# A change to a kernel

A Trainium2 kernel in raw Bass. Each change is traced through the code before it is run; then its result is given, and at the end why.

## The inputs

The reference program's inputs, by name, type and shape:

~~~text
x: float32 [8, 2048, 128]
adj: int32 [2048, 2048]
L0_gnn_W: float32 [128, 128]
L0_gnn_a: float32 [256, 1]
L0_gnn_node_weights: float32 [2048]
L0_gnn_node_bias: float32 [2048]
L0_gnn_ln_gamma: float32 [128]
L0_gnn_ln_beta: float32 [128]
L1_gnn_W_q: float32 [128, 128]
L1_gnn_W_k: float32 [128, 128]
L1_gnn_W_v: float32 [128, 128]
L1_gnn_W_o: float32 [128, 128]
L1_gnn_b_o: float32 [128]
L2_gnn_W_self: float32 [128, 128]
L2_gnn_b_self: float32 [128]
L2_gnn_W_neigh: float32 [128, 128]
L2_gnn_b_neigh: float32 [128]
L3_gnn_W: float32 [128, 128]
L3_gnn_a: float32 [256, 1]
~~~

## The kernel

This version passes the check below. Parts that the changes do not touch are left out, as marked.

~~~python
from contextlib import ExitStack
import concourse.bass as bass
from concourse import mybir
ALU = mybir.AluOpType
ACT = mybir.ActivationFunctionType
AX = mybir.AxisListType
F32 = mybir.dt.float32
F16 = mybir.dt.float16
BF16 = mybir.dt.bfloat16
I32 = mybir.dt.int32
P = 128
B = 8
N = 2048
F = 128
T = N // P
HEADS = 4
HD = F // HEADS
BANK = 512
CH = N // BANK
# ... lines 20 to 23 left out
class Scope:
# ... lines 25 to 27 left out
    def sb(self, name, shape, dtype=F32):
        return self.stack.enter_context(self.nc.sbuf_tensor(f"{self.name}_{name}", shape, dtype))
    def ps(self, name, shape, dtype=F32):
        return self.stack.enter_context(self.nc.psum_tensor(f"{self.name}_{name}", shape, dtype))
    def sem(self, name):
        sem = self.nc.alloc_semaphore(name=f"{self.name}_{name}")
        self.used_sems.append(sem)
        return sem
# ... lines 36 to 45 left out
def norm_stats(nc, dve, st, tmp, done, base):
# ... lines 47 to 49 left out
    nc.vector.tensor_tensor(ssq, st[:, :, 2], st[:, :, 5], ALU.add).then_inc(done, 1)
    dve.wait_ge(done, base + 2)
    nc.vector.scalar_tensor_tensor(out=diff, in0=diff, scalar=0.25, in1=diff,
                                   op0=ALU.mult, op1=ALU.mult).then_inc(done, 1)
    dve.wait_ge(done, base + 3)
    nc.vector.tensor_scalar(ssq, ssq, 1.0 / F, LN_EPS, ALU.mult, ALU.add).then_inc(done, 1)
    dve.wait_ge(done, base + 5)
    nc.vector.tensor_tensor(var, ssq, diff, ALU.add).then_inc(done, 1)
def norm_shift(nc, dve, tmp, rstd, shift, done, rooted, roots):
    dve.wait_ge(rooted, roots)
    nc.vector.scalar_tensor_tensor(out=shift, in0=tmp[:, 0, :], scalar=-0.5, in1=rstd,
                                   op0=ALU.mult, op1=ALU.mult).then_inc(done, 1)
# ... lines 62 to 64 left out
NORM_STEPS = 7
def masks_and_nodes0(nc, io, keep):
    E = F + 2
    THREES = [range(t, min(t + 3, T)) for t in range(0, T, 3)]
    TH = len(THREES)
    with ExitStack() as stack:
        s = Scope(nc, stack, "p0")
        adj_in = s.sb("adj_in", [P, 2, N], I32)
# ... lines 73 to 81 stand in the diff
        gamma = s.sb("gamma", [P, F])
        beta = s.sb("beta", [P, F])
# ... lines 84 to 86 left out
        ba = s.sb("ba", [P, 2])
        ba_sum = s.sb("ba_sum", [P, 1])
# ... lines 89 to 97 stand in the diff
        rstd_x, shift_x = s.sb("rstd_x", [P, T]), s.sb("shift_x", [P, T])
        rstd_h = s.sb("rstd_h", [P, T])
        own = s.sb("own", [P, T])
        minus_half = s.sb("minus_half", [P, T])
        mt_ps = s.ps("mt_ps", [P, 2, T, P], BF16)
        tp_ps = s.ps("tp_ps", [P, 2, BANK])
        pj_ps = s.ps("pj_ps", [P, 2, BANK])
        weights_in, consts_ready, ident_ready = s.sem("weights_in"), s.sem("consts_ready"), s.sem("ident_ready")
        adj_loaded, x_loaded = [s.sem(f"adj_loaded{k}") for k in range(2)], [s.sem(f"x_loaded{k}") for k in range(2)]
# ... lines 107 to 114 stand in the diff
        projected, h0_kept, h1_ready = s.sem("projected"), s.sem("h0_kept"), s.sem("h1_ready")
        gamma_done, h_ready, h_stored = s.sem("gamma_done"), s.sem("h_ready"), s.sem("h_stored")
        own_done, scores_kept = s.sem("own_done"), s.sem("scores_kept")
        block = s.block()
        CHAIN = NORM_STEPS + 1
        CHAIN_H = 5
        def batches(eng, turn):
            turn(0, 0, 0)
            with eng.Fori(0, B // 2 - 1) as i:
                turn(2 * i + 1, 1, i)
                turn(2 * i + 2, 0, i + 1)
            turn(B - 1, 1, B // 2 - 1)
        def last(b):
# ... lines 128 to 133 stand in the diff
                sp.dma_start(flat(x[k][:]), node_tiles(io["x"], b)).then_inc(x_loaded[k], 16)
            def load_adj(b, k):
                rows = io["adj"].rearrange("(p t) j -> p t j", t=T)[:, bass.ds(2 * b + k, 1), :]
                sp.dma_start(adj_in[:, k, :], rows.rearrange("p one j -> p (one j)")).then_inc(adj_loaded[k], 16)
            def store_mbias(b, k):
                sp.wait_ge(mbias_ready, 2 * b + k + 1)
                sp.dma_start(io["mask_bias"][bass.ds((2 * b + k) * P, P), :], mbias[:, k, :]).then_inc(mbias_stored[k], 16)
# ... lines 141 to 214 stand in the diff
                                        ALU.mult, ALU.add).then_inc(mbias_ready, 1)
            def stats_x(b, k, half):
                dve.wait_ge(x_loaded[k], 16 * (half + 1))
                for t in range(T):
                    ins = nc.vector.bn_stats(st_x[:, t, :], x[k][:, t, :])
                ins.then_inc(chain_x, 1)
                dve.wait_ge(chain_x, b * CHAIN + 1)
# ... lines 222 to 233 stand in the diff
                nc.vector.tensor_tensor(ssq, st_h[:, :, 2], st_h[:, :, 5], ALU.add).then_inc(chain_h, 1)
                dve.wait_ge(chain_h, base + 3)
                nc.vector.tensor_scalar(ssq, ssq, 1.0 / F, LN_EPS, ALU.mult, ALU.add).then_inc(chain_h, 1)
# ... lines 237 to 246 stand in the diff
                                        ALU.add).then_inc(scores_kept, 1)
            def affine(b):
                dve.wait_ge(h1_ready, b + 1)
                nc.vector.tensor_tensor(h1[:], h1[:], gamma[:].unsqueeze(1).to_broadcast([P, T, F]), ALU.mult).then_inc(gamma_done, 1)
                dve.wait_ge(gamma_done, b + 1)
                dve.wait_ge(h_stored, 16 * b)
                nc.vector.tensor_tensor(h[:, :, 0:F], h1[:], beta[:].unsqueeze(1).to_broadcast([P, T, F]), ALU.add).then_inc(h_ready, 1)
            def prepare():
                dve.wait_ge(weights_in, 16 * 7)
                nc.vector.tensor_reduce(w_mean[:], w_in[:], AX.X, ALU.add).then_inc(prepared, 1)
                nc.vector.tensor_tensor(ga[:], a12[:], gamma[:].unsqueeze(1).to_broadcast([P, 2, F]), ALU.mult).then_inc(prepared, 1)
                for k in range(2):
                    nc.vector.tensor_tensor_reduce(out=products[:, k, :], in0=a12[:, k, :], in1=beta[:], scale=1.0, scalar=0.0,
                                                   op0=ALU.mult, op1=ALU.add, accum_out=ba[:, k:k + 1]).then_inc(prepared, 1)
                dve.wait_ge(prepared, 4)
                nc.vector.tensor_scalar(w_mean[:], w_mean[:], 1.0 / F, None, ALU.mult).then_inc(prepared, 1)
                nc.vector.tensor_tensor(ba_sum[:], ba[:, 0:1], ba[:, 1:2], ALU.add).then_inc(prepared, 1)
                dve.wait_ge(prepared, 6)
                nc.vector.tensor_scalar(w[:, 0:F], w_in[:], w_mean[:, 0:1], None, ALU.subtract).then_inc(w_ready, 1)
                dve.wait_ge(w_ready, 1)
                for k in range(2):
# ... lines 268 to 339 stand in the diff
            act.wait_ge(weights_in, 16 * 7)
            nc.scalar.activation(nw1[:], nw[:], ACT.Identity, bias=1.0).then_inc(nw1_ready, 1)
            act.wait_ge(nw1_ready, 1)
            act.wait_ge(ident_ready, 2)
# ... lines 344 to 351 stand in the diff
                pe.wait_ge(m01_ready, 2 * b + k + 1)
                pe.wait_ge(mt_kept, 2 * b + k + 1)
# ... lines 354 to 365 stand in the diff
                pe.wait_ge(hT_kept, CH * b + THREES[n][-1] // 4 + 3)
                pe.wait_ge(h0_kept, TH * b + n + 1)
                for k, t in enumerate(THREES[n]):
# ... lines 369 to 394 stand in the diff
            batches(pe, turn)
def row_shifts(nc, io, keep, name, first):
    CENTRE, HEAD = 0.65, 0.35
    with ExitStack() as stack:
# ... lines 399 to 402 left out
        ones = s.sb("ones", [2 * B, P])
# ... lines 404 to 406 left out
        own = s.sb("own", [P, B, T])
        other = s.sb("other", [P, B, T])
# ... lines 409 to 414 stand in the diff
        ones_ready, ext_done, ext_turned, diag_done, spread = (s.sem("ones_ready"), s.sem("ext_done"), s.sem("ext_turned"),
                                                               s.sem("diag_done"), s.sem("spread"))
        span_done, exponents, factors = s.sem("span_done"), s.sem("exponents"), s.sem("factors")
        rows_turned, rows_kept, rows_stored = s.sem("rows_turned"), s.sem("rows_kept"), s.sem("rows_stored")
        block = s.block()
        s1, s2 = keep["s1"], keep["s2"]
        by_batch = [P, B, T]
# ... lines 422 to 427 stand in the diff
            nc.vector.tensor_reduce(ext[:, B:2 * B], s2[:], AX.X, ALU.min, negate=True).then_inc(ext_done, 1)
            dve.wait_ge(ext_turned, 1)
            nc.vector.tensor_reduce(ext_col[:], ext_ps[:], AX.X, ALU.max).then_inc(diag_done, 1)
            dve.wait_ge(diag_done, 1)
            nc.vector.tensor_scalar(ext_diag[:], keep["ident"][0:2 * B, 0:2 * B], ext_col[:, 0:1], None, ALU.mult).then_inc(diag_done, 1)
            dve.wait_ge(spread, 1)
            nc.vector.tensor_copy(ext_all[:], all_ps[:]).then_inc(span_done, 1)
            dve.wait_ge(span_done, 1)
            top = ext_all[:, 0:B].unsqueeze(2).to_broadcast(by_batch)
            nc.vector.tensor_tensor(span[:], ext_all[:, 0:B], ext_all[:, B:2 * B], ALU.add).then_inc(span_done, 1)
            nc.vector.tensor_tensor(own[:], s1[:], top, ALU.add).then_inc(span_done, 1)
            nc.vector.tensor_tensor(other[:], s2[:], top, ALU.subtract).then_inc(span_done, 1)
            dve.wait_ge(span_done, 3)
            nc.vector.tensor_scalar(low[:], span[:], -CENTRE, None, ALU.mult).then_inc(span_done, 1)
            nc.vector.tensor_scalar(high[:], span[:], HEAD, None, ALU.mult).then_inc(span_done, 1)
            nc.vector.scalar_tensor_tensor(out=own[:], in0=own[:], scalar=0.0, in1=span[:].unsqueeze(2).to_broadcast(by_batch),
                                           op0=ALU.max, op1=ALU.min).then_inc(span_done, 1)
            dve.wait_ge(span_done, 7)
            nc.vector.scalar_tensor_tensor(out=own_e[:], in0=own[:], scalar=1.0 - SLOPE, in1=low[:].unsqueeze(2).to_broadcast(by_batch),
                                           op0=ALU.mult, op1=ALU.add).then_inc(exponents, 1)
# ... lines 448 to 460 stand in the diff
            nc.scalar.activation(factor[:], own_e[:], ACT.Exp).then_inc(factors, 1)
            act.wait_ge(exponents, 2)
# ... lines 463 to 466 left out
        def _(pe):
            pe.wait_ge(ext_done, 2)
            nc.tensor.transpose(ext_ps[:], ext[:], keep["ident"][:]).then_inc(ext_turned, 1)
            pe.wait_ge(ones_ready, 1)
            pe.wait_ge(diag_done, 2)
# ... lines 472 to 477 stand in the diff
            sp.dma_start(io["u_rows"].rearrange("b (t p) -> (b t) p", p=P), rows[:]).then_inc(rows_stored, 16)
            sp.wait_ge(rows_stored, 16)
def gat_attention(nc, io, keep, name, x_in, x_out, residual_elu):
    HALF = N // 2
    IT = HALF // P
    STEPS = 4 * T
    PB = 4
    FIN = (10, 12, 14)
    STAGES = 3 if residual_elu else 1
    with ExitStack() as stack:
# ... lines 488 to 498 left out
        acc = s.ps("acc", [P, 2, 3, BANK])
# ... lines 500 to 539 left out
        def _(dve):
            def stored_before(half, stores):
                dve.wait_ge(o_stored[1 - half], 16 * stores)
            def finish(k, half, n, stores, loads):
# ... lines 544 to 552 left out
                for it in range(IT):
                    add = h[:, k, half * IT + it, 0:F] if residual_elu else x[:, k, half * IT + it, :]
                    last = nc.vector.scalar_tensor_tensor(out=(y if residual_elu else o)[:, it, :], in0=tile(half, it)[:, 0:F],
# ... lines 556 to 647 left out
        hn = s.sb("hn", [P, T, F])
# ... lines 649 to 657 left out
        tp_ps = s.ps("tp_ps", [P, 2, BANK])
        qk_ps = s.ps("qk_ps", [P, 4, BANK])
        v_ps = s.ps("v_ps", [P, 2, BANK])
        weights_in, consts_ready, x_loaded = s.sem("weights_in"), s.sem("consts_ready"), [s.sem(f"x_loaded{k}") for k in range(2)]
# ... lines 662 to 666 left out
        CHAIN = NORM_STEPS + 1
# ... lines 668 to 690 left out
            def first():
                load(0, 0)
                load(1, 1)
                for buf, m in ((wqk[0], "L1_gnn_W_q"), (wqk[1], "L1_gnn_W_k"), (wv, "L1_gnn_W_v")):
                    sp.dma_start(buf[:], io[m][:]).then_inc(weights_in, 16)
            def turn(b, k, i):
                if not last_two(i):
                    sp.wait_ge(normed, CH * (b + 1))
                    load(b + 2, k)
                store(b, k, i)
# ... lines 701 to 734 left out
            def first():
                stats(0, 0, 0)
                shifts(0)
            def turn(b, k, i, more=True):
                if more:
                    stats(b + 1, 1 - k, i + k)
                dve.wait_ge(stored[k], 80 * i)
                split(b, k, i, 0)
                if more:
                    shifts(b + 1)
                for q in range(1, CH):
                    split(b, k, i, q)
# ... lines 747 to 757 left out
            def first():
                for q in range(CH):
                    norm(0, 0, q)
            def keep_hT(b, q):
                act.wait_ge(turned, CH * b + q + 1)
                nc.scalar.copy(hT[:, q * BANK:(q + 1) * BANK], tp_ps[:, q % 2, :]).then_inc(hT_kept, 1)
            def turn(b, k, i, more=True):
                act.wait_ge(stored[k], 80 * i)
                keep_hT(b, 0)
                for q in range(CH):
                    if q + 1 < CH:
                        keep_hT(b, q + 1)
                    if q >= 1 and more:
                        norm(b + 1, 1 - k, q - 1)
                    for a in range(2):
                        c = 2 * q + a
                        act.wait_ge(qk_done, QK * b + c + 1)
                        nc.scalar.copy(hi[k][a][:, q * BANK:(q + 1) * BANK], qk_ps[:, c % 4, :]).then_inc(hi_done, 1)
                if more:
                    norm(b + 1, 1 - k, CH - 1)
# ... lines 778 to 781 left out
            def turn_nodes(b, q):
                pe.wait_ge(normed, CH * b + q + 1)
                pe.wait_ge(hT_kept, CH * b + q + 1)
                for t in range(4 * q, 4 * q + 4):
                    mm = nc.tensor.transpose(tp_ps[:, q % 2, (t % 4) * P:(t % 4 + 1) * P], hn[:, t, :], keep["ident"][:])
                mm.then_inc(turned, 1)
# ... lines 788 to 806 left out
def head_attention(nc, io, keep):
    SCALE = float(HD) ** -0.5
    K = 3 * HD
    STEPS = CH * T
    BODY = 2 * STEPS
    CHUNKS = 2 * CH
    RT = T // CH
    UNITS = RT * CH
    TURN = UNITS // 4
    SLOTS = UNITS + 1
    PB, LAG = 4, 3
    SB, MB = 2, 2
    mine = [g for g in range(BODY) if g % 4 == 1]
    with ExitStack() as stack:
# ... lines 821 to 834 left out
        qk_loaded, v_loaded = [s.sem(f"qk_loaded{u}") for u in range(2)], [s.sem(f"v_loaded{u}") for u in range(2)]
# ... lines 836 to 853 left out
        LOADS = 16 * 12
        def target(c):
            return (c + 2) // CHUNKS, (c + 2) % CHUNKS // CH, (c + 2) % CH
        def slots(first):
            return list(range(-1, UNITS)) if first else [*range(TURN), -1, *range(TURN, UNITS)]
        def of_step(jt):
            return [k for k, n in enumerate(slots(False)) if (TURN if n < 0 else n) == jt]
# ... lines 861 to 870 left out
        def _(sp):
# ... lines 872 to 879 left out
            def store(b, c):
                sp.wait_ge(o_kept, 2 * CH * b + c + 1 + 2)
                u, rows = c // CH, slice(c % CH * BANK, (c % CH + 1) * BANK)
# ... lines 883 to 888 left out
            with sp.Fori(0, B) as b:
                following = (b + 1) % B
# ... lines 891 to 911 left out
        def _(pe):
            def slot(k, chunk, u, c, first=False):
# ... lines 914 to 919 left out
                if n < 0:
                    mm = nc.tensor.transpose(mx_ps[0:2 * RT, buf, 0, 0:P], mrow[:], keep["ident"][:])
                else:
                    t, kc = RT * c + n // CH, n % CH
                    for a in range(2):
                        hi = slice(a * HD, (a + 1) * HD)
                        mm = nc.tensor.matmul(mx_ps[:, buf, a, :], qs[u][a][hi, t * P:(t + 1) * P], ks[u][a][hi, kc * BANK:(kc + 1) * BANK],
                                              start=True, stop=True)
                mm.then_inc(mx_scored, 1)
            def weigh(g, i):
                u, c, jt = g // STEPS, g // T, g % T
                if jt == 0:
# ... lines 932 to 938 left out
                for a in range(2):
                    mm = nc.tensor.matmul(o_ps[2 * HD * a:2 * HD * a + HD + 1, c % 2, :], v[u][:, jt, a, :], w[:, g % PB, a, :],
                                          start=(jt == 0), stop=(jt == T - 1))
                mm.then_inc(weighed, 1)
            pe.sem_inc(weighed, PB)
            pe.sem_inc(mx_scored, 1)
            pe.wait_ge(qk_loaded[0], LOADS)
            for chunk in range(2):
                for k in range(SLOTS):
                    slot(k, chunk, 0, chunk, chunk == 0)
            pe.wait_ge(units_ready, 4)
            with pe.Fori(0, B) as i:
# ... lines 951 to 956 stand in the diff
                        n = 2 * g + a
# ... lines 958 to 968 stand in the diff
                        slot(k, CHUNKS * i + g // T + 2, tu, tc)
# ... lines 970 to 972 left out
        def _(dve):
            def slot(k, chunk, c, parity, masks, first=False):
                n, buf = slots(first)[k], ring(k, c % 2)
                if n < 0 and first:
                    return
                due = SLOTS * chunk + k + 1
                if n < 0:
                    dve.wait_ge(mx_scored, due)
                    dve.wait_ge(shift_stored, 16 * (chunk - 1))
                    nc.vector.tensor_scalar(mshift[:], mx_ps[0:2 * RT, buf, 0, 0:P], -1.0 / SHIFT_UNIT, None,
                                            ALU.mult).then_inc(shift_ready, 1)
                    dve.wait_ge(shift_ready, chunk)
                    dve.sem_inc(mx_taken, 1)
                else:
                    if not isinstance(due, int):
# ... lines 988 to 991 left out
                    for a in range(2):
                        last = nc.vector.tensor_tensor_reduce(out=mx_ps[:, buf, a, :], in0=mx_ps[:, buf, a, :],
                                                              in1=mbias[:, t, kc * BANK:(kc + 1) * BANK], scale=1.0, scalar=-3.0e38,
                                                              op0=ALU.add, op1=ALU.max,
                                                              accum_out=mx[:, parity, a * RT + n // CH, kc:kc + 1])
# ... lines 997 to 1000 left out
            def mask(g, i):
                if g in mine:
                    c, jt = g // T % CH, g % T
                    dve.wait_ge(exp_done, 2 * (BODY * i + g + 1) + SB)
                    nc.vector.tensor_tensor(w[:, g % PB], w[:, g % PB],
                                            keep["mask_t"][:, jt, c * BANK:(c + 1) * BANK].unsqueeze(1).to_broadcast([P, 2, BANK]),
                                            ALU.mult).then_inc(masked_dve, 1)
# ... lines 1008 to 1022 left out
        def _(act):
            def keep_rows(c, i):
                act.wait_ge(weighed, BODY * i + (c + 1) * T + PB)
                act.wait_ge(o_stored[c % 2], 64 * (CH * i + c // 2))
                for a in range(2):
                    rows = slice(2 * HD * a, 2 * HD * a + HD + 1)
                    ins = nc.scalar.copy(oe[rows, c % 2, :], o_ps[rows, c % 2, :])
# ... lines 1030 to 1043 left out
        def _(pool):
            with pool.Fori(0, B) as i:
                for g in range(BODY):
                    if g in mine:
                        continue
                    c, jt = g // T % CH, g % T
# ... lines 1050 to 1053 left out
def nodes2(nc, io, keep):
    GB = 4
    with ExitStack() as stack:
# ... lines 1057 to 1064 left out
        hn = s.sb("hn", [P, T, F])
        hT = s.sb("hT", [P, N])
        g = s.sb("g", [P, T, 2, F], F16)
        own = s.sb("own", [P, T, F])
# ... lines 1069 to 1071 left out
        bias = s.sb("bias", [P, T, F])
# ... lines 1073 to 1076 left out
        tp_ps = s.ps("tp_ps", [P, 2, BANK])
        g_ps = s.ps("g_ps", [P, GB, 2, 2 * F])
        weights_in, consts_ready, sel_ready, bias_ready = (s.sem("weights_in"), s.sem("consts_ready"), s.sem("sel_ready"),
                                                           s.sem("bias_ready"))
# ... lines 1081 to 1084 left out
        g_done, hi_done, lo_done, own_done = s.sem("g_done"), s.sem("hi_done"), s.sem("lo_done"), s.sem("own_done")
# ... lines 1086 to 1088 left out
        CHAIN = NORM_STEPS + 1
# ... lines 1090 to 1141 left out
            def first(b):
                pool.wait_ge(x1_loaded, 16 * (b + 1))
                pool.wait_ge(x2_done, CH * b)
                nc.gpsimd.tensor_tensor(x1b[:], x1[:], bo[:].unsqueeze(1).to_broadcast([P, T, F]), ALU.add).then_inc(x1b_done, 1)
# ... lines 1146 to 1189 left out
                last = nc.vector.scalar_tensor_tensor(out=bias[:, t, :], in0=bn[:], scalar=keep["has_deg"][:, t:t + 1], in1=bs[:],
                                                      op0=ALU.mult, op1=ALU.add)
# ... lines 1192 to 1206 left out
            def first(b):
                act.wait_ge(chain, (b + 1) * CHAIN)
                act.wait_ge(turned, CH * b)
                for t in range(T):
                    last = nc.scalar.activation(hn[:, t, :], x2[:, t, :], ACT.Relu, bias=shift[:, t:t + 1], scale=rstd[:, t:t + 1])
                last.then_inc(normed, 1)
            def keep_hT(b, q):
                act.wait_ge(turned, CH * b + q + 1)
                nc.scalar.copy(hT[:, q * BANK:(q + 1) * BANK], tp_ps[:, q % 2, :]).then_inc(hT_kept, 1)
# ... lines 1216 to 1241 left out
            def first(b):
                for q in range(CH):
                    pe.wait_ge(divided, CH * b + min(q + 3, CH))
                    pe.wait_ge(x2_done, CH * b + max(q - 1, 0))
                    for t in range(4 * q, 4 * q + 4):
                        mm = nc.tensor.matmul(ry_ps[:, q % 2, (t % 4) * P:(t % 4 + 1) * P], ot[:, t * P:(t + 1) * P], wo[:],
                                              start=True, stop=True)
                    mm.then_inc(y_done, 1)
            def turn_nodes(b, q):
                pe.wait_ge(hT_kept, CH * b + q + 1)
                for t in range(4 * q, 4 * q + 4):
                    mm = nc.tensor.transpose(tp_ps[:, q % 2, (t % 4) * P:(t % 4 + 1) * P], hn[:, t, :], keep["ident"][:])
                mm.then_inc(turned, 1)
# ... lines 1255 to 1275 left out
def neighbours(nc, io, keep):
    SLOTS = 4
    with ExitStack() as stack:
        s = Scope(nc, stack, "p3")
        g = s.sb("g", [P, 2, T, 2 * F], F16)
        own = s.sb("own", [P, 2, T, F])
# ... lines 1282 to 1284 left out
        hn = s.sb("hn", [P, T, F])
# ... lines 1286 to 1295 left out
        tp_ps = s.ps("tp_ps", [P, 2, BANK])
        h_ps = s.ps("h_ps", [P, 2, BANK])
        THREES = [range(t, min(t + 3, T)) for t in range(0, T, 3)]
        TH = len(THREES)
        weights_in, consts_ready, wa_done, w_ready = s.sem("weights_in"), s.sem("consts_ready"), s.sem("wa_done"), s.sem("w_ready")
# ... lines 1301 to 1304 left out
        h_done, h_kept, scores_kept, h_stored = s.sem("h_done"), s.sem("h_kept"), s.sem("scores_kept"), s.sem("h_stored")
        block = s.block()
        CHAIN = NORM_STEPS + 1
# ... lines 1308 to 1344 left out
            def first(b, tiles):
                dve.wait_ge(own_loaded, 16 * (b + 1))
                for t in tiles:
                    dve.wait_ge(summed, T * b + t + 1)
                    nc.vector.scalar_tensor_tensor(out=part[:, t, :], in0=sum_ps[:, t % SLOTS, 0:F], scalar=keep["rdeg"][:, t:t + 1],
                                                   in1=of(own, b)[:, 0, t, :], op0=ALU.mult, op1=ALU.add).then_inc(part_done, 1)
                    dve.wait_ge(part_done, T * b + t + 1)
                    nc.vector.scalar_tensor_tensor(out=part[:, t, :], in0=sum_ps[:, t % SLOTS, F:2 * F], scalar=keep["rdeg"][:, t:t + 1],
                                                   in1=part[:, t, :], op0=ALU.mult, op1=ALU.add).then_inc(used, 1)
# ... lines 1354 to 1380 left out
            def scores(b):
                dve.wait_ge(h_kept, TH * (b + 1))
                for k, m in enumerate(("s1", "s2")):
                    nc.vector.tensor_copy(keep[m][:, bass.ds(b, 1), :], dots[:, :, k:k + 1].rearrange("p t one -> p one t")).then_inc(scores_kept, 1)
# ... lines 1385 to 1418 left out
            def first(b, tiles):
                pe.wait_ge(g_loaded, 16 * (b + 1))
                for it in tiles:
                    pe.wait_ge(used, T * b + it + 1)
                    for jt in range(T):
                        mm = nc.tensor.matmul(sum_ps[:, it % SLOTS, 0:2 * F], keep["mask_t"][:, jt, it * P:(it + 1) * P],
                                              of(g, b)[:, 0, jt, :], start=(jt == 0), stop=(jt == T - 1))
                    mm.then_inc(summed, 1)
            def turn_nodes(b, qs):
                pe.wait_ge(normed, b + 1)
                for q in qs:
                    pe.wait_ge(hT_kept, CH * b + q + 1)
                    for t in range(4 * q, 4 * q + 4):
                        mm = nc.tensor.transpose(tp_ps[:, q % 2, (t % 4) * P:(t % 4 + 1) * P], hn[:, t, :], keep["ident"][:])
                    mm.then_inc(turned, 1)
# ... lines 1434 to 1463 left out
        io[name] = nc.dram_tensor(name, shape, dtype, kind="Internal").ap()
    with ExitStack() as stack:
        s = Scope(nc, stack, "keep")
        keep = {"mask_t": s.sb("mask_t", [P, T, N], BF16), "ident": s.sb("ident", [P, P]),
                "ident16": s.sb("ident16", [P, P], BF16)}
        for name in ("s1", "s2", "u", "v", "s2_08", "s2_02"):
            keep[name] = s.sb(name, [P, B, T])
        keep["rdeg"], keep["has_deg"] = s.sb("rdeg", [P, T]), s.sb("has_deg", [P, T])
# ... lines 1472 to 1496 left out
    arrays, io = {}, {}
    for name, a in laid.items():
        arrays[f"in_{name}"] = a = _np.ascontiguousarray(a)
        io[name] = nc.dram_tensor(f"in_{name}", a.shape, _mybir.dt.from_np(a.dtype), kind="ExternalInput").ap()
# ... lines 1501 to 1504 left out
~~~

## The check

Each version is built for the chip and then run in the instruction-level simulator with its race detector on. The run must end, and the outputs must be finite and agree with the reference within bounds. A version can fail by a data race, a semaphore race, a deadlock, NaN or inf, wrong values, a read of memory that it has not written, or a refusal by the build. The simulator fills memory that was never written with NaN and refuses most reads of bytes that still belong to an earlier tile.

## Change 1, to the kernel above

~~~diff
--- before.py
+++ after.py
@@ -73,9 +73,9 @@
         m01 = s.sb("m01", [P, 2, N], BF16)
         mbias = s.sb("mbias", [P, 2, N], BF16)
         x = [s.sb(f"x{k}", [P, T, F]) for k in range(2)]
-        hn = s.sb("hn", [P, T, F])
+        hn = [s.sb(f"hn{k}", [P, T, F]) for k in range(2)]
         hT = s.sb("hT", [P, N])
-        h0 = s.sb("h0", [P, T, E])
+        h0 = [s.sb(f"h0{k}", [P, T, E]) for k in range(2)]
         h1 = s.sb("h1", [P, T, F])
         h = s.sb("h", [P, T, F + 1])
         w_in, w_mean, w = s.sb("w_in", [P, F]), s.sb("w_mean", [P, 1]), s.sb("w", [P, E])
@@ -89,9 +89,13 @@
         nw = s.sb("nw", [P, T])
         nw1 = s.sb("nw1", [P, T])
         nb = s.sb("nb", [P, T])
-        nb_rows = s.sb("nb_rows", [T, P])
-        nb_spread = s.sb("nb_spread", [T, T, P])
-        ones = s.sb("ones", [T, P])
+        nb_left = s.sb("nb_left", [P, T])
+        nb_part = s.sb("nb_part", [P, 2, T], BF16)
+        nb_parts = s.sb("nb_parts", [P, 3, 32])
+        nb_rows = s.sb("nb_rows", [96, P])
+        tile_of = s.sb("tile_of", [96, T])
+        nb_spread = s.sb("nb_spread", [96, T, P], BF16)
+        ones = s.sb("ones", [96, P], BF16)
         scale = s.sb("scale", [P, T, P])
         st_x, st_h = s.sb("st_x", [P, T, 6]), s.sb("st_h", [P, T, 6])
         tmp_x, tmp_h = s.sb("tmp_x", [P, 4, T]), s.sb("tmp_h", [P, 4, T])
@@ -107,8 +111,8 @@
         m01_ready, mbias_ready = s.sem("m01_ready"), s.sem("mbias_ready")
         mbias_stored = [s.sem(f"mbias_stored{k}") for k in range(2)]
         mt_turned, mt_kept = s.sem("mt_turned"), s.sem("mt_kept")
-        nw1_ready, scale_ready, nb_turned, nb_kept, nb_ready = (s.sem("nw1_ready"), s.sem("scale_ready"), s.sem("nb_turned"),
-                                                                s.sem("nb_kept"), s.sem("nb_ready"))
+        nw1_ready, scale_ready, nb_split, nb_turned, nb_kept, nb_ready = (s.sem("nw1_ready"), s.sem("scale_ready"), s.sem("nb_split"),
+                                                                          s.sem("nb_turned"), s.sem("nb_kept"), s.sem("nb_ready"))
         prepared, w_ready = s.sem("prepared"), s.sem("w_ready")
         chain_x, rooted_x, chain_h, rooted_h = s.sem("chain_x"), s.sem("rooted_x"), s.sem("chain_h"), s.sem("rooted_h")
         x_normed, h_turned, hT_kept = s.sem("x_normed"), s.sem("h_turned"), s.sem("hT_kept")
@@ -128,6 +132,8 @@
             return isinstance(b, int) and b == B - 1
         def first(b):
             return isinstance(b, int) and b == 0
+        def late(b):
+            return isinstance(b, int) and b >= B - 2
         @block.sync
         def _(sp):
             def load_x(b, k):
@@ -141,74 +147,79 @@
             def store_h(b):
                 sp.wait_ge(h_ready, b + 1)
                 sp.dma_start(io["h_nodes"][bass.ds(b, 1)].rearrange("one p t f -> p (one t f)"), flat(h[:])).then_inc(h_stored, 16)
-            def following(b, k):
-                sp.wait_ge(x_normed, b + 1)
-                load_x(b + 2, k)
+            def load_masks(b):
                 for a in range(2):
-                    sp.wait_ge(m01_ready, 2 * (b + 1) + a + 1)
-                    load_adj(b + 2, a)
-                    store_mbias(b + 1, a)
+                    sp.wait_ge(m01_ready, 2 * (b - 1) + a + 1)
+                    load_adj(b, a)
+                    store_mbias(b - 1, a)
+            def turn(b, k, half):
+                if not isinstance(b, int) or b < B - 3:
+                    sp.wait_ge(x_normed, CH * (b + 2))
+                    load_x(b + 3, 1 - k)
+                if not late(b):
+                    load_masks(b + 2)
+                if not first(b):
+                    store_h(b - 1)
             load_x(0, 0)
             sp.dma_start(nw[:], io["L0_gnn_node_weights"][:]).then_inc(weights_in, 16)
             sp.dma_start(nb[:], io["L0_gnn_node_bias"][:]).then_inc(weights_in, 16)
             load_adj(0, 0)
+            sp.dma_start(w_in[:], io["L0_gnn_W"][:]).then_inc(weights_in, 16)
+            load_x(1, 1)
             load_adj(0, 1)
-            sp.dma_start(w_in[:], io["L0_gnn_W"][:]).then_inc(weights_in, 16)
             sp.dma_start(gamma[:], io["L0_gnn_ln_gamma"][0:1, :].partition_broadcast(P)).then_inc(weights_in, 16)
             sp.dma_start(beta[:], io["L0_gnn_ln_beta"][0:1, :].partition_broadcast(P)).then_inc(weights_in, 16)
             for k in range(2):
                 sp.dma_start(a12[:, k, :], io["L0_gnn_a"][k:k + 1, :].partition_broadcast(P)).then_inc(weights_in, 16)
-            load_x(1, 1)
-            for a in range(2):
-                sp.wait_ge(m01_ready, a + 1)
-                load_adj(1, a)
-                store_mbias(0, a)
-            following(0, 0)
+            load_masks(1)
+            sp.wait_ge(x_normed, CH)
+            load_x(2, 0)
+            turn(0, 0, 0)
             with sp.Fori(0, B // 2 - 2) as i:
-                following(2 * i + 1, 1)
-                store_h(2 * i)
-                following(2 * i + 2, 0)
-                store_h(2 * i + 1)
-            following(B - 3, 1)
-            store_h(B - 4)
+                turn(2 * i + 1, 1, i)
+                turn(2 * i + 2, 0, i + 1)
+            for b in range(B - 3, B):
+                turn(b, b % 2, b // 2)
             for a in range(2):
                 store_mbias(B - 1, a)
-            for b in range(B - 3, B):
-                store_h(b)
+            store_h(B - 1)
             for k in range(2):
                 sp.wait_ge(mbias_stored[k], 16 * B)
             sp.wait_ge(h_stored, 16 * B)
         @block.gpsimd
         def _(pool):
             def root_x(b):
-                pool.wait_ge(x_normed, b)
+                pool.wait_ge(x_normed, CH * b)
                 norm_root(nc, pool, tmp_x, minus_half[:], rstd_x[:], chain_x, b * CHAIN + NORM_STEPS, rooted_x)
             def root_h(b):
                 pool.wait_ge(h1_ready, b)
                 norm_root(nc, pool, tmp_h, minus_half[:], rstd_h[:], chain_h, (b + 1) * CHAIN_H, rooted_h)
             def turn(b, k, half):
-                if not last(b):
-                    root_x(b + 1)
-                root_h(b)
+                if not first(b):
+                    root_h(b - 1)
+                if not late(b):
+                    root_x(b + 2)
             nc.gpsimd.memset(minus_half[:], -0.5).then_inc(consts_ready, 1)
             nc.gpsimd.memset(keep["ident"][:], 0.0).then_inc(consts_ready, 1)
             nc.gpsimd.memset(keep["ident16"][:], 0.0).then_inc(consts_ready, 1)
             nc.gpsimd.memset(h[:, :, F:F + 1], 1.0).then_inc(consts_ready, 1)
             nc.gpsimd.memset(ones[:], 1.0).then_inc(consts_ready, 1)
-            pool.wait_ge(consts_ready, 5)
+            nc.gpsimd.memset(nb_parts[:], 0.0).then_inc(consts_ready, 1)
+            pool.wait_ge(consts_ready, 6)
             for m in (keep["ident"], keep["ident16"]):
                 nc.gpsimd.affine_select(out=m[:], in_=m[:], compare_op=ALU.not_equal, fill=1.0, base=0,
                                         pattern=[[-1, P]], channel_multiplier=1).then_inc(ident_ready, 1)
             root_x(0)
+            root_x(1)
             batches(pool, turn)
+            root_h(B - 1)
         @block.vector
         def _(dve):
             def mask(b, k):
                 dve.wait_ge(adj_loaded[k], 16 * (b + 1))
                 dve.wait_ge(mt_turned, 2 * b + k + 1)
                 nc.vector.tensor_scalar(m01[:, k, :].rearrange("p (t q) -> p t q", q=P),
-                                        adj_in[:, k, :].rearrange("p (q t) -> p t q", t=T), 0, 0.0, ALU.is_gt, ALU.add,
-                                        accum_out=keep["rdeg"][:, bass.ds(2 * b + k, 1)]).then_inc(m01_ready, 1)
+                                        adj_in[:, k, :].rearrange("p (q t) -> p t q", t=T), 0, None, ALU.is_gt).then_inc(m01_ready, 1)
                 dve.wait_ge(m01_ready, 2 * b + k + 1)
                 dve.wait_ge(mbias_stored[k], 16 * b)
                 nc.vector.tensor_scalar(mbias[:, k, :], m01[:, k, :], MASKED, -MASKED,
@@ -222,12 +233,12 @@
                 norm_stats(nc, dve, st_x, tmp_x, chain_x, b * CHAIN + 1)
             def shift_of_x(b):
                 norm_shift(nc, dve, tmp_x, rstd_x[:], shift_x[:], chain_x, rooted_x, b + 1)
-            def stats_h(b):
+            def stats_h(b, k):
                 base = b * CHAIN_H
                 square, ssq, var = tmp_h[:, 0, :], tmp_h[:, 1, :], tmp_h[:, 3, :]
                 dve.wait_ge(h0_kept, TH * (b + 1) + 2)
                 for t in range(T):
-                    ins = nc.vector.bn_stats(st_h[:, t, :], h0[:, t, 0:F])
+                    ins = nc.vector.bn_stats(st_h[:, t, :], h0[k][:, t, 0:F])
                 ins.then_inc(chain_h, 1)
                 dve.wait_ge(chain_h, base + 1)
                 nc.vector.tensor_tensor(square, st_h[:, :, 1], st_h[:, :, 1], ALU.mult).then_inc(chain_h, 1)
@@ -237,10 +248,10 @@
                 dve.wait_ge(chain_h, base + 4)
                 dve.wait_ge(rooted_h, b)
                 nc.vector.tensor_tensor(var, ssq, square, ALU.add).then_inc(chain_h, 1)
-            def scores(b):
+            def scores(b, k):
                 dve.wait_ge(rooted_h, b + 1)
-                nc.vector.tensor_tensor(own[:], h0[:, :, F], rstd_h[:], ALU.mult).then_inc(own_done, 1)
-                nc.vector.tensor_tensor(keep["s2"][:, bass.ds(b, 1), :].rearrange("p one t -> p (one t)"), h0[:, :, F + 1], rstd_h[:],
+                nc.vector.tensor_tensor(own[:], h0[k][:, :, F], rstd_h[:], ALU.mult).then_inc(own_done, 1)
+                nc.vector.tensor_tensor(keep["s2"][:, bass.ds(b, 1), :].rearrange("p one t -> p (one t)"), h0[k][:, :, F + 1], rstd_h[:],
                                         ALU.mult).then_inc(scores_kept, 1)
                 dve.wait_ge(own_done, b + 1)
                 nc.vector.tensor_scalar(keep["s1"][:, bass.ds(b, 1), :].rearrange("p one t -> p (one t)"), own[:], ba_sum[:, 0:1], None,
@@ -268,72 +279,102 @@
                     nc.vector.tensor_tensor_reduce(out=products[:, k, :], in0=w[:, 0:F], in1=ga[:, k, :], scale=1.0, scalar=0.0,
                                                    op0=ALU.mult, op1=ALU.add, accum_out=w[:, F + k:F + k + 1]).then_inc(w_ready, 1)
                 dve.wait_ge(nb_turned, 1)
-                nc.vector.tensor_copy(nb_rows[:], tp_ps[0:T, 0, 0:P]).then_inc(nb_kept, 1)
+                nc.vector.tensor_copy(nb_rows[:], tp_ps[0:96, 0, 0:P]).then_inc(nb_kept, 1)
                 dve.wait_ge(nb_kept, 1)
-                nc.vector.tensor_tensor(nb_spread[:], nb_rows[:].unsqueeze(1).to_broadcast([T, T, P]),
-                                        keep["ident"][0:T, 0:T].unsqueeze(2).to_broadcast([T, T, P]), ALU.mult).then_inc(nb_ready, 1)
+                nc.vector.tensor_tensor(nb_spread[:], nb_rows[:].unsqueeze(1).to_broadcast([96, T, P]),
+                                        tile_of[:].unsqueeze(2).to_broadcast([96, T, P]), ALU.mult).then_inc(nb_ready, 1)
+            def split_nb():
+                dve.wait_ge(weights_in, 16 * 7)
+                dve.wait_ge(consts_ready, 6)
+                dve.wait_ge(ident_ready, 2)
+                nc.vector.tensor_copy(nb_part[:, 0, :], nb[:]).then_inc(nb_split, 1)
+                nc.vector.tensor_tensor(tile_of[:], keep["ident"][0:96, 0:T], keep["ident"][0:96, 32:32 + T], ALU.add).then_inc(nb_split, 1)
+                dve.wait_ge(nb_split, 2)
+                nc.vector.tensor_tensor(nb_left[:], nb[:], nb_part[:, 0, :], ALU.subtract).then_inc(nb_split, 1)
+                nc.vector.tensor_tensor(tile_of[:], tile_of[:], keep["ident"][0:96, 64:64 + T], ALU.add).then_inc(nb_split, 1)
+                nc.vector.tensor_copy(nb_parts[:, 0, 0:T], nb_part[:, 0, :]).then_inc(nb_split, 1)
+                dve.wait_ge(nb_split, 5)
+                nc.vector.tensor_copy(nb_part[:, 1, :], nb_left[:]).then_inc(nb_split, 1)
+                dve.wait_ge(nb_split, 6)
+                nc.vector.tensor_copy(nb_parts[:, 1, 0:T], nb_part[:, 1, :]).then_inc(nb_split, 1)
+                nc.vector.tensor_tensor(nb_parts[:, 2, 0:T], nb_left[:], nb_part[:, 1, :], ALU.subtract).then_inc(nb_split, 1)
             def turn(b, k, half):
+                if not first(b):
+                    stats_h(b - 1, 1 - k)
                 if not last(b):
                     mask(b + 1, 0)
-                    stats_x(b + 1, 1 - k, half + k)
-                stats_h(b)
+                if not late(b):
+                    stats_x(b + 2, k, half + 1)
                 if not last(b):
-                    shift_of_x(b + 1)
                     mask(b + 1, 1)
-                scores(b)
+                if not first(b):
+                    scores(b - 1, 1 - k)
+                if not late(b):
+                    shift_of_x(b + 2)
                 if not first(b):
                     affine(b - 1)
             stats_x(0, 0, 0)
             mask(0, 0)
             shift_of_x(0)
+            stats_x(1, 1, 0)
+            split_nb()
+            mask(0, 1)
             prepare()
-            mask(0, 1)
+            shift_of_x(1)
             batches(dve, turn)
+            stats_h(B - 1, 1)
+            scores(B - 1, 1)
             affine(B - 1)
         @block.scalar
         def _(act):
             def keep_mask(b, k):
                 act.wait_ge(mt_turned, 2 * b + k + 3)
                 nc.scalar.activation(keep["mask_t"][:, :, bass.ds((2 * b + k) * P, P)], mt_ps[:, k], ACT.Copy).then_inc(mt_kept, 1)
-            def norm_x(b, k):
-                act.wait_ge(chain_x, (b + 1) * CHAIN)
-                act.wait_ge(h_turned, CH * b)
-                for t in range(T):
-                    ins = nc.scalar.activation(hn[:, t, :], x[k][:, t, :], ACT.Relu, bias=shift_x[:, t:t + 1],
+            def norm_x(b, k, q):
+                if q == 0:
+                    act.wait_ge(chain_x, (b + 1) * CHAIN)
+                for t in range(4 * q, 4 * q + 4):
+                    ins = nc.scalar.activation(hn[k][:, t, :], x[k][:, t, :], ACT.Relu, bias=shift_x[:, t:t + 1],
                                                scale=rstd_x[:, t:t + 1])
                 ins.then_inc(x_normed, 1)
             def keep_hT(b, q):
                 act.wait_ge(h_turned, CH * b + q + 1)
                 nc.scalar.copy(hT[:, q * BANK:(q + 1) * BANK], tp_ps[:, q % 2, :]).then_inc(hT_kept, 1)
-            def keep_h0(b, n):
+            def keep_h0(b, k, n):
                 tiles = THREES[n]
                 act.wait_ge(projected, TH * b + n + 1)
-                nc.scalar.copy(h0[:, tiles[0]:tiles[0] + len(tiles), :],
+                nc.scalar.copy(h0[k][:, tiles[0]:tiles[0] + len(tiles), :],
                                pj_ps[:, n % 2, 0:len(tiles) * E].rearrange("p (t f) -> p t f", f=E)).then_inc(h0_kept, 1)
-            def keep_nodes(b):
-                act.wait_ge(scores_kept, 2 * b)
-                keep_hT(b, 0)
-                keep_hT(b, 1)
-                keep_h0(b, 0)
-                keep_h0(b, 1)
-                keep_hT(b, 2)
-                keep_h0(b, 2)
-                keep_hT(b, 3)
-                for n in range(3, TH):
-                    keep_h0(b, n)
-            def norm_h(b):
+            def norm_h(b, k):
                 act.wait_ge(rooted_h, b + 1)
                 act.wait_ge(h_ready, b)
                 for t in range(T):
-                    ins = nc.scalar.activation(h1[:, t, :], h0[:, t, 0:F], ACT.Copy, scale=rstd_h[:, t:t + 1])
+                    ins = nc.scalar.activation(h1[:, t, :], h0[k][:, t, 0:F], ACT.Copy, scale=rstd_h[:, t:t + 1])
                 ins.then_inc(h1_ready, 1)
             def turn(b, k, half):
-                keep_nodes(b)
+                def ahead(q):
+                    if not last(b):
+                        norm_x(b + 1, 1 - k, q)
+                if not first(b):
+                    act.wait_ge(scores_kept, 2 * (b - 1))
+                keep_hT(b, 0)
+                keep_hT(b, 1)
+                ahead(0)
+                keep_h0(b, k, 0)
+                keep_h0(b, k, 1)
+                keep_hT(b, 2)
+                ahead(1)
+                keep_h0(b, k, 2)
+                keep_hT(b, 3)
+                ahead(2)
+                keep_h0(b, k, 3)
                 keep_mask(b, 0)
+                keep_h0(b, k, 4)
+                ahead(3)
+                keep_h0(b, k, 5)
                 keep_mask(b, 1)
-                if not last(b):
-                    norm_x(b + 1, 1 - k)
-                norm_h(b)
+                if not first(b):
+                    norm_h(b - 1, 1 - k)
             act.sem_inc(mt_kept, 2)
             act.sem_inc(hT_kept, 2)
             act.sem_inc(h0_kept, 2)
@@ -344,8 +385,10 @@
             for t in range(T):
                 ins = nc.scalar.activation(scale[:, t, :], keep["ident"][:], ACT.Copy, scale=nw1[:, t:t + 1])
             ins.then_inc(scale_ready, 1)
-            norm_x(0, 0)
+            for q in range(CH):
+                norm_x(0, 0, q)
             batches(act, turn)
+            norm_h(B - 1, 1)
         @block.tensor
         def _(pe):
             def turn_mask(b, k):
@@ -354,12 +397,13 @@
                 for t in range(T):
                     mm = nc.tensor.transpose(mt_ps[:, k, t, :], m01[:, k, t * P:(t + 1) * P], keep["ident16"][:])
                 mm.then_inc(mt_turned, 1)
-            def turn_nodes(b, q):
+            def turn_nodes(b, k, q):
+                pe.wait_ge(x_normed, CH * b + q + 1)
                 pe.wait_ge(hT_kept, CH * b + q + 1)
                 nc.tensor.matmul(tp_ps[:, q % 2, :], ones[:], nb_spread[:, 4 * q:4 * q + 4, :].rearrange("k t p -> k (t p)"),
                                  start=True, stop=False, skip_group_check=True)
                 for t in range(4 * q, 4 * q + 4):
-                    mm = nc.tensor.matmul(tp_ps[:, q % 2, (t % 4) * P:(t % 4 + 1) * P], hn[:, t, :], scale[:, t, :],
+                    mm = nc.tensor.matmul(tp_ps[:, q % 2, (t % 4) * P:(t % 4 + 1) * P], hn[k][:, t, :], scale[:, t, :],
                                           start=False, stop=True, skip_group_check=True)
                 mm.then_inc(h_turned, 1)
             def project(b, n):
@@ -369,26 +413,27 @@
                     mm = nc.tensor.matmul(pj_ps[:, n % 2, k * E:(k + 1) * E], hT[:, t * P:(t + 1) * P], w[:], start=True, stop=True)
                 mm.then_inc(projected, 1)
             def turn(b, k, half):
-                pe.wait_ge(x_normed, b + 1)
-                turn_nodes(b, 0)
-                turn_nodes(b, 1)
+                turn_nodes(b, k, 0)
+                turn_nodes(b, k, 1)
                 project(b, 0)
                 project(b, 1)
-                turn_nodes(b, 2)
+                turn_nodes(b, k, 2)
                 project(b, 2)
-                turn_nodes(b, 3)
-                for n in range(3, TH):
-                    project(b, n)
+                turn_nodes(b, k, 3)
+                project(b, 3)
+                project(b, 4)
+                project(b, 5)
                 if not last(b):
                     turn_mask(b + 1, 0)
                     turn_mask(b + 1, 1)
             pe.sem_inc(mt_turned, 2)
             pe.wait_ge(ident_ready, 2)
             pe.wait_ge(weights_in, 16 * 7)
-            nc.tensor.transpose(tp_ps[0:T, 0, 0:P], nb[:], keep["ident"][:]).then_inc(nb_turned, 1)
+            pe.wait_ge(nb_split, 8)
+            nc.tensor.transpose(tp_ps[0:96, 0, 0:P], nb_parts[:].rearrange("p k t -> p (k t)"), keep["ident"][:]).then_inc(nb_turned, 1)
             turn_mask(0, 0)
             turn_mask(0, 1)
-            pe.wait_ge(consts_ready, 5)
+            pe.wait_ge(consts_ready, 6)
             pe.wait_ge(scale_ready, 1)
             pe.wait_ge(w_ready, 3)
             pe.wait_ge(nb_ready, 1)
@@ -409,6 +454,9 @@
         own_e, other_e, value_e = s.sb("own_e", [P, B, T]), s.sb("other_e", [P, B, T]), s.sb("value_e", [P, B, T])
         factor = s.sb("factor", [P, B, T])
         rows = s.sb("rows", [P, P])
+        ones16 = s.sb("ones16", [P, 1], BF16)
+        deg_ps = s.ps("deg_ps", [P, T])
+        deg_done = s.sem("deg_done")
         ext_ps = s.ps("ext_ps", [2 * B, P])
         all_ps = s.ps("all_ps", [P, 2 * B])
         rows_ps = s.ps("rows_ps", [P, P])
@@ -422,6 +470,8 @@
         @block.gpsimd
         def _(pool):
             nc.gpsimd.memset(ones[:], 1.0).then_inc(ones_ready, 1)
+            if first:
+                nc.gpsimd.memset(ones16[:], 1.0).then_inc(ones_ready, 1)
         @block.vector
         def _(dve):
             nc.vector.tensor_reduce(ext[:, 0:B], s2[:], AX.X, ALU.max).then_inc(ext_done, 1)
@@ -448,13 +498,14 @@
             nc.vector.scalar_tensor_tensor(out=other_e[:], in0=other[:], scalar=SLOPE - 1.0,
                                            in1=low[:].unsqueeze(2).to_broadcast(by_batch), op0=ALU.mult, op1=ALU.add).then_inc(exponents, 1)
             nc.vector.tensor_tensor(value_e[:], other[:], high[:].unsqueeze(2).to_broadcast(by_batch), ALU.add).then_inc(exponents, 1)
+            dve.wait_ge(rows_turned, 1)
+            nc.vector.tensor_copy(rows[:], rows_ps[:]).then_inc(rows_kept, 1)
             if first:
-                nc.vector.tensor_scalar(keep["has_deg"][:], keep["rdeg"][:], 0.0, None, ALU.is_gt)
-                nc.vector.tensor_scalar(keep["rdeg"][:], keep["rdeg"][:], 1.0, None, ALU.max).then_inc(span_done, 1)
+                dve.wait_ge(deg_done, 1)
+                nc.vector.tensor_scalar(keep["has_deg"][:], deg_ps[:], 0.0, None, ALU.is_gt)
+                nc.vector.tensor_scalar(keep["rdeg"][:], deg_ps[:], 1.0, None, ALU.max).then_inc(span_done, 1)
                 dve.wait_ge(span_done, 8)
                 nc.vector.reciprocal(keep["rdeg"][:], keep["rdeg"][:])
-            dve.wait_ge(rows_turned, 1)
-            nc.vector.tensor_copy(rows[:], rows_ps[:]).then_inc(rows_kept, 1)
         @block.scalar
         def _(act):
             act.wait_ge(exponents, 1)
@@ -472,6 +523,13 @@
             nc.tensor.matmul(all_ps[:], ones[:], ext_diag[:], start=True, stop=True).then_inc(spread, 1)
             pe.wait_ge(factors, 1)
             nc.tensor.transpose(rows_ps[:], factor[:].rearrange("p b t -> p (b t)"), keep["ident"][:]).then_inc(rows_turned, 1)
+            if first:
+                pe.wait_ge(ones_ready, 2)
+                for it in range(T):
+                    for jt in range(T):
+                        mm = nc.tensor.matmul(deg_ps[:, it:it + 1], keep["mask_t"][:, jt, it * P:(it + 1) * P], ones16[:],
+                                              start=(jt == 0), stop=(jt == T - 1))
+                mm.then_inc(deg_done, 1)
         @block.sync
         def _(sp):
             sp.wait_ge(rows_kept, 1)
@@ -951,6 +1009,11 @@
                 for g in range(BODY):
                     u, r = g // STEPS, g % STEPS
                     c, jt = r // T, r % T
+                    on, tu, tc = target(g // T)
+                    if jt == 0 and tc == 0:
+                        pe.wait_ge(qk_loaded[tu], LOADS * (i + on + 1))
+                    mine_now = of_step(jt)
+                    slot(mine_now[0], CHUNKS * i + g // T + 2, tu, tc)
                     if jt == 0:
                         pe.wait_ge(shift_placed, 32 * (CHUNKS * i + g // T + 1))
                     for a in range(2):
@@ -958,11 +1021,6 @@
                         pe.wait_ge(exp_done, 2 * BODY * i + (n + 1 if n else SB))
                         nc.tensor.matmul(sc_ps[:, n % SB, :], ks[u][a][:, jt * P:(jt + 1) * P],
                                          qs[u][a][:, c * BANK:(c + 1) * BANK], start=True, stop=True).then_inc(scored, 1)
-                    on, tu, tc = target(g // T)
-                    if jt == 0 and tc == 0:
-                        pe.wait_ge(qk_loaded[tu], LOADS * (i + on + 1))
-                    mine_now = of_step(jt)
-                    slot(mine_now[0], CHUNKS * i + g // T + 2, tu, tc)
                     if g >= LAG:
                         weigh(g - LAG, i)
                     for k in mine_now[1:]:
~~~

### Trace

1. Inventory, in diff order.
- Buffers: `hn` and `h0` become pairs. `nb_left`, `nb_part`, `nb_parts`, `tile_of` are new; `nb_rows`, `nb_spread`, `ones` become 96 rows, the last two BF16.
- Semaphores: `nb_split` is new. `x_normed` now counts CH=4 per batch.
- `late(b)` is new: `isinstance(b, int) and b >= B - 2`.
- SP: `load_masks` and `turn` replace `following`. `load_x(b + 3)` moves a batch ahead, and `store_h(b - 1)` is in the turn.
- Pool: `root_h(b - 1)`, then `root_x(b + 2)`; `root_x(1)` is in the prologue; one more memset.
- DVE: `mask` loses its accumulator; `split_nb` is added; `stats_h`/`scores` lag a batch; `stats_x(b + 2)` and `shift_of_x(b + 2)` lead two.
- ACT: `norm_x` in quarters; `norm_h` lags.
- PE: waits for `x_normed` per quarter; three-part bias transpose.
- `row_shifts`: `ones16`, `deg_ps`, `deg_done`; degrees come from matmuls.
- `head_attention`: `slot(mine_now[0], ...)` moves before the scores.

2. Space. In phase 0, PSUM holds `mt_ps` 2·16·128·2 = 8192 B (4 banks), `tp_ps` 2 and `pj_ps` 2: all 8 banks, unchanged. SBUF grows by about 8 KiB (`hn`) and 8.1 KiB (`h0`), while `nb_spread` falls from 8 to 4 KiB. The large printed buffers sum to roughly 185 to 195 KiB, including `mask_t` at 64 KiB, under the 208 KiB usable.

3. Bias prologue. `split_nb` waits for `weights_in` 112, `consts_ready` 6 and `ident_ready` 2. The `nb_parts` memset is one of those six. Its first two operations reach `nb_split` 2, the next three 5, then 6, then 8. PE waits for 8 before transposing 96 columns into `tp_ps[0:96, 0, 0:P]`, within bank 0 of `tp_ps`. `tile_of` has ones at rows t, 32+t and 64+t; the padding rows hold zeros. DVE copies out from partition 0 and PE waits for `nb_ready` before its turns. Every byte is written before it is read.

4. Can the prologue stall? SP issues all seven weight loads before `load_masks(1)`. `mask(0, 1)` comes before `prepare`, so PE's `turn_mask(0, 1)` can proceed. `root_x(1)` waits for `x_normed` 4, which `norm_x(0, 0, q)` supplies after `chain_x` 8. Then `shift_of_x(1)` gets `rooted_x` 2 and `chain_x` reaches 16. No cycle is here.

5. First turn, b=0. DVE runs `mask(1, 0)` with `adj_loaded[0]` 32 from `load_masks(1)` and `mt_turned` 3 from two increments plus one mask transpose. `stats_x(2, 0, 1)` waits for `x_loaded[0]` 32: batches 0 and 2 were loaded into `x[0]`, so it is met. `shift_of_x(2)` waits for `rooted_x` 3. Pool's `root_x(2)` waits for `x_normed` 8, supplied by `ahead(0)` to `ahead(3)`, whose `chain_x` 16 is already there. SP waits for the same 8, then loads batch 3.

6. Middle turn, b=3. ACT waits for `scores_kept` 4, i.e. scores of batches 0 and 1, before writing `h0[1]`, last used by batch 1. `norm_x(4)` writes `hn[0]`, whose reader was PE in batch 2; `keep_hT(2, 3)` already waited for `h_turned` 12. `rstd_x` for batch 5 is written after `x_normed` 20, when `norm_x(4)` is done. `norm_h(2, 0)` waits for `rooted_h` 3, which Pool supplies after `chain_h` 15. `affine(2)` follows `h1_ready` 3, and SP stores batch 2 after `h_ready` 3. The middle is ordered.

7. Last turns: does every engine stop at the same batch? B=8. `batches` is unchanged: `turn(0, 0, 0)`, then `Fori(0, B // 2 - 1)` with i = 0, 1, 2, giving turns 1 to 6, then static `turn(B - 1, 1, ...)`. Thus batch 6 comes from `turn(2 * i + 2, 0, i + 1)` with i=2, inside the hardware loop.
SP instead has `Fori(0, B // 2 - 2)` for turns 1 to 4, and `for b in range(B - 3, B)` makes 5, 6, 7 Python integers.

8. What does `late(6)` give on DVE and Pool? In `Fori`, b is an expression of the loop register, so `isinstance(b, int)` is false and `late(b)` is False while the body is built. That one body serves i=2 too. The old code tested only `last(b)`, whose value B−1 was peeled; `B - 2` is not peeled. The guard therefore takes effect only at the static b=7.

9. DVE at b=6, k=0, half=3. After `stats_h(5, 1)` and `mask(7, 0)` it reaches `stats_x(8, 0, 4)`, whose first line is `dve.wait_ge(x_loaded[k], 16 * (half + 1))`, that is `x_loaded[0] >= 80`. Loads into `x[0]` are batches 0, 2, 4 and 6: 4·16 = 64. SP's condition `b < B - 3` allows `load_x(b + 3)` only up to b=4, which loads batch 7 into `x[1]`. No further increment exists. DVE waits for ever.

10. Might anything release it? Only `load_x` increments `x_loaded[0]`. Pool at b=6 separately runs `root_x(8)`, which needs `chain_x` 8·8+7 = 71, and those increments come from the DVE work behind the same wait. SP's `load_masks` is done after turn 5 and its `store_h(5)` needs `affine(5)`, also behind the wait. `mask(7, 1)` never comes, so PE cannot finish `turn_mask(7, 1)` either.

11. Remaining places. The degree matmuls: each column's `start=True` clears the bank's bits, not data, as the Trainium skill's PSUM page states, and each group is finished before the next starts, so earlier columns stand. `deg_done` covers the DVE read, and `ones_ready` 2 covers `ones16`. In `head_attention` the `qk_loaded` wait moves along with the slot. The inner waits of `slot` are left out in part; that phase comes after the stall in any case.

12. Weighing. The buffer pairs and new prologue operands trace clean in the printed lines. The certain fault, on every schedule, is that DVE's loop body for batch 6 asks for batch 8, at `x_loaded[0] >= 80` against a total of 64. It occurs in phase 0, before any later phase. The run is expected to hang.

Verdict before the run: it deadlocks (chance of passing: 3 in 100).

### Result

The version deadlocked.

~~~text
DeadlockException: Deadlock detected!
simulate(): machine quiescent with 18 timeline(s) still parked — deadlock:
  core 0 I-1086: parked on SemWait { wait: SyncWait { sync_type: semaphore, id: 135, ant_name: Some("p0_scores_kept"), wait_mode: sem_ge_imm, wait_value: Some(12), wait_reg: None }, receive_overhead_ns: 4 }
  core 0 I-1533: parked on SemWait { wait: SyncWait { sync_type: semaphore, id: 107, ant_name: Some("p0_m01_ready"), wait_mode: sem_ge_reg, wait_value: None, wait_reg: Some("PE_tmp_1530") }, receive_overhead_ns: 12 }
  core 0 I-213: parked on SemWait { wait: SyncWait { sync_type: semaphore, id: 132, ant_name: Some("p0_h_ready"), wait_mode: sem_ge_imm, wait_value: Some(6), wait_reg: None }, receive_overhead_ns: 0 }
  core 0 I-291: parked on SemWait { wait: SyncWait { sync_type: semaphore, id: 121, ant_name: Some("p0_chain_x"), wait_mode: sem_ge_reg, wait_value: None, wait_reg: Some("Pool_tmp_288") }, receive_overhead_ns: 35 }
  core 0 I-633: parked on SemWait { wait: SyncWait { sync_type: semaphore, id: 105, ant_name: Some("p0_x_loaded0"), wait_mode: sem_ge_reg, wait_value: None, wait_reg: Some("DVE_tmp_630") }, receive_overhead_ns: 7 }
[cut]
~~~

## Trying a fix

Steps 7 to 9 found it. The cut message shows DVE at `p0_x_loaded0`, Pool at `p0_chain_x`, ACT at `p0_scores_kept` 12 and SP at `p0_h_ready` 6. Batch 6 must become a Python integer in `batches`, which serves DVE and Pool alike, so that `late` can act.

~~~diff
--- before.py
+++ after.py
@@ -125,8 +125,9 @@
         def batches(eng, turn):
             turn(0, 0, 0)
-            with eng.Fori(0, B // 2 - 1) as i:
+            with eng.Fori(0, B // 2 - 2) as i:
                 turn(2 * i + 1, 1, i)
                 turn(2 * i + 2, 0, i + 1)
-            turn(B - 1, 1, B // 2 - 1)
+            for b in range(B - 3, B):
+                turn(b, b % 2, b // 2)
         def last(b):
             return isinstance(b, int) and b == B - 1
~~~

The loop now makes turns 1 to 4, and 5, 6 and 7 are static with the same parity and half. Turn 5 asks for batch 7 at `x_loaded[1]` 64, which four loads supply; turns 6 and 7 skip the work ahead. No buffer or semaphore is added. Later phases have not run yet: the degree matmuls beside the copy of `rows_ps`, and the earlier `slot` whose waits are partly left out, remain the risk. Chance of passing: 80 in 100.

The patched version passed the check.

The pass confirms that the static turns 5, 6 and 7 end at the right batch on DVE, Pool, ACT and PE, and that `row_shifts` and the earlier `slot` hold in the simulator; the patched version was not run on a chip. The patch cures the fault. Turn 6 does not skip all the work ahead, as was written before the run: it skips `stats_x`, `shift_of_x` and `root_x` for batch 8, but still runs `mask(7, 0)`, `mask(7, 1)` and `norm_x` for batch 7. The patch keeps every buffer pair and every lead of the change; its cost is a longer written-out tail. No other printed place needs the same mend.

## Why change 1 failed

A Python guard is settled once, when the body of a hardware loop is built, so in a loop of several trips it can skip work for one batch alone only if that batch stands outside the loop; this comes from the code. Before the change the guard was `last(b)`, and `B - 1` was already peeled. No increment of `x_loaded[0]` exists beyond 64, so a chip would hang too; that is not run.

The trace in hindsight. The trace's forecast was right, and by the real cause. Steps 7 to 9 decided it. Step 10's knock-on waits match the message for Pool, SP and PE; ACT's wait at `scores_kept` 12 was not foretold.

The wait in `norm_root` rests on a body left out, though the message shows Pool parked on that semaphore. Step 11 left part of `slot` open. The failing run stopped before `row_shifts` and `head_attention`; the patched version, which differs from it only in `batches`, passed with those parts as they stand.

To carry over. When a change makes stages run further ahead under a Python guard such as `isinstance(b, int) and b >= B - 2`, check in every engine's loop that each batch the guard must stop is peeled out of `Fori`, and compare the last trip's wait value with the total increments.
